# A change to a kernel

A Trainium2 kernel in raw Bass. Each change is traced through the code before it is run; then its result is given, and at the end why.

## The inputs

From the reference program:

~~~python
kernel_name = 'mk_adj_preln_d1_adj_r2_024428'
_drawn_inputs = setup_inputs
def setup_inputs(seed: int=0):
    np.random.seed(seed)
    _w = jnp.asarray
    def _rec_inputs():
        import jax
        import jax.numpy as jnp
        _gk = jax.random.key(seed)
        x = -0.0002928 + 1 * jax.random.normal(jax.random.fold_in(_gk, 1), (8, 1024, 256), jnp.float32)
        _a = jax.random.bernoulli(jax.random.fold_in(_gk, 2), 0.015625, (8, 1024, 1024))
        _a = jnp.logical_or(_a, jnp.swapaxes(_a, -1, -2))
        _a = jnp.logical_or(_a, jnp.eye(1024, dtype=bool))
        adj = _a.astype(jnp.int32)
        return (x, adj)
    x, adj = _rec_inputs()
    def _L0_gnn_setup():
        import jax, jax.numpy as jnp
        import numpy as np
        L = 3
        D = 256
        B, N = (8, 512)
        EPS = 1e-05
        def layernorm(x, gamma, beta):
            mu = jnp.mean(x, axis=-1, keepdims=True)
            var = jnp.var(x, axis=-1, keepdims=True)
            return (x - mu) * jax.lax.rsqrt(var + EPS) * gamma + beta
        key = jax.random.key(seed)
        ks = jax.random.split(key, 12)
        s = 1.0 / np.sqrt(D)
        node_features = jax.random.normal(ks[0], (B, N, D), dtype=jnp.float32)
        adjacency_matrix = jax.random.randint(ks[1], (B, N, N), 0, 2, dtype=jnp.int32)
        return {'node_features': node_features, 'adjacency_matrix': adjacency_matrix, 'attn_w': jax.random.normal(ks[2], (L, 2 * D), dtype=jnp.float32) * (1.0 / np.sqrt(2 * D)), 'attn_b': jax.random.normal(ks[3], (L,), dtype=jnp.float32) * 0.01, 'W1': jax.random.normal(ks[4], (L, D, 4 * D), dtype=jnp.float32) * s, 'b1': jnp.zeros((L, 4 * D), dtype=jnp.float32), 'W2': jax.random.normal(ks[5], (L, 4 * D, D), dtype=jnp.float32) * (1.0 / np.sqrt(4 * D)), 'b2': jnp.zeros((L, D), dtype=jnp.float32), 'g1': jnp.ones((L, D), dtype=jnp.float32), 'beta1': jnp.zeros((L, D), dtype=jnp.float32), 'g2': jnp.ones((L, D), dtype=jnp.float32), 'beta2': jnp.zeros((L, D), dtype=jnp.float32)}
    _L0_gnn_all = _L0_gnn_setup()
    _L0_gnn_in = {k: v for k, v in _L0_gnn_all.items() if k in ('attn_w', 'attn_b', 'W1', 'b1', 'W2', 'b2', 'g1', 'beta1', 'g2', 'beta2')}
    del _L0_gnn_all
    return {'x': x, 'adj': adj, 'L0_gnn_attn_w': _L0_gnn_in['attn_w'], 'L0_gnn_attn_b': _L0_gnn_in['attn_b'], 'L0_gnn_W1': _L0_gnn_in['W1'], 'L0_gnn_b1': _L0_gnn_in['b1'], 'L0_gnn_W2': _L0_gnn_in['W2'], 'L0_gnn_b2': _L0_gnn_in['b2'], 'L0_gnn_g1': _L0_gnn_in['g1'], 'L0_gnn_beta1': _L0_gnn_in['beta1'], 'L0_gnn_g2': _L0_gnn_in['g2'], 'L0_gnn_beta2': _L0_gnn_in['beta2']}
def setup_inputs(seed=0):
    import zlib
    import numpy as np
    out = dict(_drawn_inputs(seed))
    spreads = {'L0_gnn_b1': (0.0, 0.1),
     'L0_gnn_b2': (0.0, 0.1),
     'L0_gnn_g1': (1.0, 0.2),
     'L0_gnn_beta1': (0.0, 0.1),
     'L0_gnn_g2': (1.0, 0.2),
     'L0_gnn_beta2': (0.0, 0.1)}
    factors = {'L0_gnn_attn_b': 192.224}
    for name, (base, spread) in spreads.items():
        noise = np.random.default_rng([zlib.crc32(name.encode()), seed]).standard_normal(out[name].shape)
        drawn = base * np.exp(spread * noise) if base else spread * noise
        out[name] = jnp.asarray(drawn.astype(out[name].dtype))
    for name, factor in factors.items():
        out[name] = (out[name] * factor).astype(out[name].dtype)
    return out
~~~

## The kernel

This version passes the check below. Parts that the changes do not touch are left out, as marked.

~~~python
import concourse.bass as bass
from concourse import mybir
from contextlib import ExitStack
def gnn_kernel(nc, x, adj, attn_w, attn_b, W1, b1, W2, b2, g1, beta1, g2, beta2, out):
    f32, f16, bf16 = mybir.dt.float32, mybir.dt.float16, mybir.dt.bfloat16
    i32, u8 = mybir.dt.int32, mybir.dt.uint8
    ALU, ACT, AX = mybir.AluOpType, mybir.ActivationFunctionType, mybir.AxisListType
    RMAX = bass.bass_isa.ReduceOp.max
    B, N, D = x.shape
    L, F = b1.shape
    P = 128
    NT, DT, FT = N // P, D // P, F // P
    NC, CT = 2, NT // 2
    CN = CT * P
    PAIRS = B // 2
    EPS, SLOPE = 1e-5, 0.2
    OUTSIDE = -3.0e38
    PSCALE = 128.0
    WN = DT * F
    x_v = x.rearrange("b (t p) d -> b p t d", p=P)
    out_v = out.rearrange("b (t p) d -> b p t d", p=P)
    adj_v = adj.rearrange("b (t p) n -> b t p n", p=P)
    W1_v = W1.rearrange("l (c p) f -> l p c f", p=P)
    W2_v = W2.rearrange("l (c p) d -> l p c d", p=P)
    halves_dram = nc.dram_tensor("weight_halves", [L, P, 4 * WN], f16, kind="Internal").ap()
    ctx = ExitStack()
    with ctx:
        def sb(name, shape, dt):
            return ctx.enter_context(nc.sbuf_tensor(name, shape, dt))
        def sem(name):
            return ctx.enter_context(nc.semaphore(name))
        X = [sb(f"X{s}", [P, NT, D], f32) for s in range(2)]
        XH = [sb(f"XH{s}", [P, NT, D + 1], f16) for s in range(2)]
        XL = [sb(f"XL{s}", [P, NT, D], f16) for s in range(2)]
        BIAS = [sb(f"BIAS{s}", [P, NT, N], bf16) for s in range(2)]
        MASK = [sb(f"MASK{s}", [P, NT, N], u8) for s in range(2)]
        PH = sb("PH", [P, NT, N], f16)
        PL = sb("PL", [P, NT, N], f16)
        HTH = sb("HTH", [P, DT, CN], f16)
        HTL = sb("HTL", [P, DT, CN], f16)
        GR = 4
        GH = sb("GH", [P, GR, CN], f16)
        GL = sb("GL", [P, GR, CN], f16)
        WS = sb("WS", [P, 4, WN], f16)
        ER = 5
        E = sb("E", [P, ER, N], f32)
        US = sb("US", [P, N], f32)
        ADJ = sb("ADJ", [P, 2, N], i32)
        XO = sb("XO", [P, CT, D], f32)
        ROWS = sb("ROWS", [P, 6, L * D], f32)
        G1, BB, G2, BE2, WI, WJ = range(6)
        B1 = sb("B1", [P, L * FT], f32)
        GB1 = sb("GB1", [P, 2, L * DT], f32)
        AB = sb("AB", [P, L], f32)
        AB2 = sb("AB2", [P, 1], f32)
        XN = ADJ[:, :, :].bitcast(f32).rearrange("p a n -> p (a n)").rearrange("p (t d) -> p t d", d=D)
        IDF = sb("IDF", [P, P], f32)
        IDB = sb("IDB", [P, P], bf16)
        KP = 3 * 2 * NT
        SEL = sb("SEL", [KP, 2 * NT, P], bf16)
        NHALF = sb("NHALF", [P, CT], f32)
        JUNKN = sb("JUNKN", [P, N], bf16)
        JUNK = [JUNKN[:, 2 * D * i:2 * D * (i + 1)].bitcast(f32) for i in range(2)]
        DIAG = sb("DIAG", [P, P], f32)
        SI = [sb(f"SI{s}", [P, NT], f32) for s in range(2)]
        SJ = [sb(f"SJ{s}", [P, NT], f32) for s in range(2)]
        SJS = [sb(f"SJS{s}", [P, NT], f32) for s in range(2)]
        MX = sb("MX", [P, NT], f32)
        T1 = sb("T1", [P, NT], f32)
        T2 = sb("T2", [P, NT], f32)
        UV = sb("UV", [P, 2, NT], f32)
        REST = sb("REST", [P, 2, NT], f32)
        PARTW = sb("PARTW", [P, P], bf16)
        PARTS = PARTW[:, 0:KP].rearrange("p (a b c) -> p a b c", a=3, b=2)
        PT = sb("PT", [KP, P], bf16)
        RC = sb("RC", [P, NT], f32)
        BN = sb("BN", [P, NT, 6], f32)
        MV = sb("MV", [P, NT, 2], f32)
        MVB = sb("MVB", [P, NT, 2], f32)
        VE = sb("VE", [P, CT], f32)
        EPSC = sb("EPSC", [P, CT], f32)
        RS = sb("RS", [P, NT], f32)
        RSB = sb("RSB", [P, NT], f32)
        NMR = sb("NMR", [P, NT], f32)
        NMB = sb("NMB", [P, NT], f32)
        MAXES = sb("MAXES", [P, 7], f32)
        MAXED = sb("MAXED", [P, 7], f32)
        BOUND = sb("BOUND", [P, 5], f32)
        K = 10 + DT
        AW1, AW2, AH, AG, AXN, AXE, D1, D2, AB_, ABN, GS = range(11)
        LC = sb("LC", [P, L * K], f32)
        VC = sb("VC", [P, K], f32)
        SC = sb("SC", [P, K], f32)
        SB1 = sb("SB1", [P, FT], f32)
        VW = sb("VW", [P, 2, D], f32)
        AX0 = sb("AX0", [P, 1], f32)
        INV = sb("INV", [P, 5], f32)
        R = ctx.enter_context(nc.psum_tensor("R", [P, 4 * 512], f32))
        FB = [ctx.enter_context(nc.psum_tensor(f"FB{i}", [P, 512], f32)) for i in range(2)]
        AC = [ctx.enter_context(nc.psum_tensor(f"AC{i}", [P, 512], f32)) for i in range(2)]
        RU, RV = R[:, 0:N], R[:, N:2 * N]
        RT = R[:, N:N + P // 2].bitcast(bf16)
        RM = [R[:, 512 * i:512 * i + 512].bitcast(bf16) for i in range(4)]
        const_in, const_ready = sem("const_in"), sem("const_ready")
        raw_in, maxes_ready, maxed, halves_ready, halves_out = (
            sem(n) for n in ("raw_in", "maxes_ready", "maxed", "halves_ready", "halves_out"))
        w1_in, w2_in = sem("w1_in"), sem("w2_in")
        x_in = [sem(f"x_in{s}") for s in range(2)]
        adj_in = [sem(f"adj_in{i}") for i in range(2)]
        adj_used, bias_ready, mask_turned, mask_ready = (
            sem(n) for n in ("adj_used", "bias_ready", "mask_turned", "mask_ready"))
        batch_var, batch_rstd, batch_norm = sem("batch_var"), sem("batch_rstd"), sem("batch_norm")
        batch_relu, xn_in, beta_done = sem("batch_relu"), sem("xn_in"), sem("beta_done")
        batch_scored, sp_steps = sem("batch_scored"), sem("sp_steps")
        xo_in, xo_sum, out_done = sem("xo_in"), sem("xo_sum"), sem("out_done")
        acc_full, acc_free = sem("acc_full"), sem("acc_free")
        f_full, f_free = sem("f_full"), sem("f_free")
        var_ready, rstd_ready = sem("var_ready"), sem("rstd_ready")
        nmr_ready, n_ready, r_ready, scored = (
            sem(k) for k in ("nmr_ready", "n_ready", "r_ready", "scored"))
# ... lines 121 to 125 left out
        exps, e_max, u_copied = sem("exps"), sem("e_max"), sem("u_copied")
        p_f, p_hi, p_lo = sem("p_f"), sem("p_hi"), sem("p_lo")
        v_chain, a_chain, g_chain = sem("v_chain"), sem("a_chain"), sem("g_chain")
        ACC_N, FB_N = NT - 2 + 2 * NC, 2 + NC * (DT + FT)
        FULL_N, FF1_N = NT + NC, NC * (DT + FT)
        CONSTS = 11
        def h_use(c, d):
            return 2 + (DT + FT) * c + d
        def f_use(c, f):
            return 2 + (DT + FT) * c + DT + f
        WIDE = f_use(0, 4)
        def f_bank(i):
            return FB[i % 2] if i < WIDE or i % 4 < 2 else R[:, 512 * (i % 2):512 * (i % 2) + 512]
        def f_before(i):
            return (i - 2 if i < WIDE + 2 else i - 4) + 1 + 2
        VWB = E[:, 4, 0:L * D]
        FF_N = NC * FT
        def need(eng, s, v):
            if not (isinstance(v, int) and v <= 0):
                eng.wait_ge(s, v)
        def row(k, l):
            return ROWS[:, k, bass.ds(l * D, D)]
        def steps(eng, body):
            with eng.Fori(0, PAIRS) as p:
                with eng.Fori(0, L - 1) as l:
                    body(p, l, L * p + l, False)
                body(p, L - 1, L * p + (L - 1), True)
        block = ctx.enter_context(nc.Block())
        @block.sync
        def _(sp):
            for k, t in ((G1, g1), (BB, beta1), (G2, g2), (BE2, beta2)):
                sp.dma_start(ROWS[:, k, :], t.rearrange("l d -> (l d)").partition_broadcast(P)).then_inc(const_in, 16)
            sp.dma_start(VWB[:, :], b2.rearrange("l d -> (l d)").partition_broadcast(P)).then_inc(const_in, 16)
            for k, c in ((WI, 0), (WJ, D)):
                sp.dma_start(ROWS[:, k, :].rearrange("p (l d) -> p l d", l=L),
                             attn_w[:, c:c + D].partition_broadcast(P)).then_inc(const_in, 16)
            with nc.allow_non_contiguous_dma(reason="a few kilobytes of biases, once"):
                sp.dma_start(B1[:, :].rearrange("p (l f) -> p l f", l=L),
                             b1.rearrange("l (f p) -> p l f", p=P)).then_inc(const_in, 16)
                for k, t in ((0, g1), (1, beta1)):
                    sp.dma_start(GB1[:, k, :].rearrange("p (l c) -> p l c", l=L),
                                 t.rearrange("l (c p) -> p l c", p=P)).then_inc(const_in, 16)
            sp.dma_start(AB[:, :], attn_b.partition_broadcast(P)).then_inc(const_in, 16)
            def load_adj(v, b, free=0):
                for r in range(NT):
                    if r >= free:
                        need(sp, adj_used, NT * v + r - 1)
                    sp.dma_start(ADJ[:, r % 2, :], adj_v[b, r]).then_inc(adj_in[r % 2], 16)
            for l in range(L):
                need(sp, halves_ready, l)
                sp.dma_start(E[:, 0:2, :], W1_v[l]).then_inc(raw_in, 16)
                sp.dma_start(E[:, 2:4, :].rearrange("p a (c d) -> p (a c) d", d=D), W2_v[l]).then_inc(raw_in, 16)
                if l == 0:
                    for s in range(2):
                        sp.dma_start(X[s][:, :, :], x_v[s]).then_inc(x_in[s], 16)
                if l >= 1:
                    sp.wait_ge(halves_ready, l)
                    sp.dma_start(halves_dram[l - 1], (PH if l % 2 else PL)[:, :, :]).then_inc(halves_out, 16)
            sp.wait_ge(halves_ready, L)
            sp.dma_start(halves_dram[L - 1], (PH if L % 2 else PL)[:, :, :]).then_inc(halves_out, 16)
            sp.wait_ge(halves_out, 16 * L)
            for s in range(2):
                load_adj(s, s)
            def body(p, l, it, last):
                need(sp, f_free, 2 * FB_N * it + 2)
                sp.dma_start(WS[:, 0:2, :], halves_dram[bass.ds(l, 1), :, 0:2 * WN]).then_inc(w1_in, 16)
                need(sp, ff2_done, 2 * FF_N * it + GR)
                sp.dma_start(WS[:, 2:4, :], halves_dram[bass.ds(l, 1), :, 2 * WN:4 * WN]).then_inc(w2_in, 16)
                if last:
                    nxt = (p + 1) % PAIRS
                    for s in range(2):
                        sp.wait_ge(batch_scored, 2 * p + s + 2)
                        sp.sem_inc(sp_steps, 1)
                        sp.wait_ge(x_final, 2 * it + 1 + 2 * s)
                        load_adj(2 * p + s + 2, bass.ds(2 * nxt + s, 1), free=2)
                        sp.wait_ge(adj_used, NT * (2 * p + s + 3))
                        sp.dma_start(XN, x_v[bass.ds(2 * nxt + s, 1)]).then_inc(xn_in, 16)
                        for c in range(NC):
                            ts = slice(CT * c, CT * c + CT)
                            done = 2 * (2 * p + s) + c
                            sp.wait_ge(out_done, 16 * done + 16)
                            sp.dma_start(XO[:, :, :], x_v[bass.ds(2 * p + s, 1), :, ts, :]).then_inc(xo_in, 16)
                            sp.wait_ge(xo_sum, done + 1)
                            sp.dma_start(out_v[bass.ds(2 * p + s, 1), :, ts, :], XO[:, :, :]).then_inc(out_done, 16)
            sp.sem_inc(out_done, 16)
            steps(sp, body)
            sp.wait_ge(out_done, 16 * (B * NC + 1))
        @block.gpsimd
        def _(pool):
            n = [0]
            def link(ins):
                n[0] += 1
                ins.then_inc(g_chain, 1)
                pool.wait_ge(g_chain, n[0])
# ... lines 220 to 235 left out
            def rstd(mv, rs, c, ready, n_ready, done):
                pool.wait_ge(ready, n_ready)
                link(pool.tensor_tensor(VE[:, :], mv[:, CT * c:CT * c + CT, 1], EPSC[:, :], ALU.add))
                pool.tensor_tensor(rs[:, CT * c:CT * c + CT], VE[:, :], NHALF[:, :], ALU.pow).then_inc(done, 1)
                pool.wait_ge(done, n_ready)
            def spread_row(k, l):
                return row(k, l).unsqueeze(1).to_broadcast([P, CT, D])
            def batch(v):
                need(pool, batch_relu, NC * v)
                for c in range(NC):
                    rstd(MVB, RSB, c, batch_var, NC * v + c + 1, batch_rstd)
# ... lines 247 to 249 left out
            def p_lower(k, j):
                pool.wait_ge(p_hi, NT * k + j + 1)
                pool.tensor_tensor(PL[:, j, :], E[:, j % ER, :], PH[:, j, :], ALU.subtract).then_inc(p_lo, 1)
            for j in range(NT):
                p_lower(0, j)
            def body(p, l, it, last):
                pool.sem_clear(g_chain)
                n[0] = 0
                for s in range(2):
                    U = 2 * it + s
                    def affine(c, ready, n_ready, g, b, done):
                        xs = X[s][:, CT * c:CT * c + CT, :]
                        pool.wait_ge(ready, n_ready)
                        pool.sem_inc(g_chain, 1)
                        n[0] += 1
                        link(pool.tensor_tensor(xs, xs, spread_row(g, l), ALU.mult))
                        ins = pool.tensor_tensor(xs, xs, spread_row(b, l), ALU.add)
                        if done is None:
                            link(ins)
                        else:
                            ins.then_inc(done, 1)
                    def finished(c):
                        affine(c, scored, 2 * U + c + 1, G2, BE2, x_final if c == NC - 1 and not last else None)
                        if last:
                            done = 2 * (2 * p + s) + c
                            pool.wait_ge(xo_in, 16 * done + 16)
                            pool.tensor_tensor(XO[:, :, :], XO[:, :, :], X[s][:, CT * c:CT * c + CT, :],
                                               ALU.add).then_inc(xo_sum, 1)
                    rstd(MV, RS, 0, var_ready, 4 * U + 1, rstd_ready)
                    rstd(MV, RS, 1, var_ready, 4 * U + 2, rstd_ready)
                    affine(0, f_full, FF1_N * U + DT, G1, BB, r_ready)
                    for j in range(0, 4):
                        p_lower(U + 1, j)
                    rstd(MV, RS, 0, var_ready, 4 * U + 3, rstd_ready)
                    affine(1, f_full, FF1_N * U + (DT + FT) + DT, G1, BB, r_ready)
                    if last:
                        batch(2 * p + s + 2)
                    for j in range(4, 8):
                        p_lower(U + 1, j)
                    rstd(MV, RS, 1, var_ready, 4 * U + 4, rstd_ready)
                    for c in range(NC):
                        finished(c)
            steps(pool, body)
        @block.scalar
        def _(act):
            n = [0]
            def link(ins):
                n[0] += 1
                ins.then_inc(a_chain, 1)
                act.wait_ge(a_chain, n[0])
            PCOL = AB2[:, 0:1]
            def x_upper(s, k, ax):
                act.wait_ge(x_final, k + 1)
                act.activation(XH[s][:, :, D:D + 1], ax.unsqueeze(1).to_broadcast([P, NT, 1]), ACT.Copy)
                act.activation(XH[s][:, :, 0:D], X[s][:, :, :], ACT.Copy, scale=ax).then_inc(x_hi, 1)
            def batch_rows(v, rows):
                for c in range(NC):
                    act.wait_ge(batch_norm, NC * v + c + 1)
                    for t in range(CT * c, CT * c + CT):
                        ins = act.activation(rows[:, t, :], rows[:, t, :], ACT.Relu,
                                             bias=NMB[:, t:t + 1], scale=RSB[:, t:t + 1])
                    ins.then_inc(batch_relu, 1)
            def batch_mask(s, v):
                for j in range(NT):
                    act.wait_ge(mask_turned, NT * v + j + 1)
                    act.activation(MASK[s][:, j, :], RM[j % 4], ACT.Relu, bias=PCOL).then_inc(mask_ready, 1)
            def copy_u(k):
                act.wait_ge(rows_ready, 2 * k + 2)
                need(act, e_max, NT * k)
                act.activation(US[:, :], RU, ACT.Copy).then_inc(u_copied, 1)
            def exp_tile(s, k, j):
                act.wait_ge(e_max, NT * k + j + 1)
                act.activation(E[:, j % ER, :], E[:, j % ER, :], ACT.Exp, bias=SJ[s][:, j:j + 1]).then_inc(exps, 1)
            def p_upper(k, j):
                act.wait_ge(p_f, NT * k + j + 1)
                act.activation(PH[:, j, :], E[:, j % ER, :], ACT.Copy).then_inc(p_hi, 1)
            act.wait_ge(const_in, 16 * CONSTS)
            act.wait_ge(const_ready, 5)
            for v in range(2):
                batch_rows(v, X[v])
                act.wait_ge(batch_relu, NC * v + NC)
                act.sem_inc(x_final, 1)
            act.wait_ge(batch_relu, NC * 2)
            x_upper(0, 0, AX0[:, :])
            for v in range(2):
                batch_mask(v, v)
            copy_u(0)
            for js in (range(0, 4), range(4, 8)):
                for j in js:
                    exp_tile(0, 0, j)
                for j in js:
                    p_upper(0, j)
            def body(p, l, it, last):
# ... lines 343 to 347 left out
                for s in range(2):
                    U, o = 2 * it + s, 1 - s
                    def normed(c):
                        act.wait_ge(nmr_ready, 2 * U + c + 1)
                        for t in range(CT * c, CT * c + CT):
                            ins = act.activation(X[s][:, t, :], X[s][:, t, :], ACT.Identity,
                                                 bias=NMR[:, t:t + 1], scale=RS[:, t:t + 1])
                        ins.then_inc(n_ready, 1)
                    def ht_upper(c, d):
                        act.wait_ge(f_full, FF1_N * U + (DT + FT) * c + d + 1)
                        act.activation(HTH[:, d, :], f_bank(h_use(c, d))[:, :], ACT.Copy,
                                       scale=SC[:, GS + d:GS + d + 1]).then_inc(ht_hi, 1)
                    def gelu(c, f):
                        k = FT * c + f
                        act.wait_ge(f_full, FF1_N * U + (DT + FT) * c + DT + f + 1)
                        fb = f_bank(f_use(c, f))
                        link(act.activation(fb[:, :], fb[:, :], ACT.Gelu,
                                            bias=SB1[:, f:f + 1], scale=SC[:, D1:D1 + 1]))
                        act.wait_ge(ff2_done, FF_N * U + k + 1)
                        act.activation(GH[:, k % GR, :], fb[:, :], ACT.Copy,
                                       scale=SC[:, AG:AG + 1]).then_inc(g_hi, 1)
# ... lines 369 to 393 left out
                    for j in range(4, 8):
                        exp_tile(o, U + 1, j)
                    gelu(1, 3)
                    for j in range(4, 8):
                        p_upper(U + 1, j)
                        gelu(1, j)
                    if last:
                        batch_rows(2 * p + s + 2, XN)
                        batch_mask(s, 2 * p + s + 2)
                        act.wait_ge(xo_sum, 2 * (2 * p + s) + 2)
                        act.wait_ge(batch_relu, NC * (2 * p + s + 3))
                        act.activation(X[s][:, :, :], XN, ACT.Copy).then_inc(x_final, 1)
            steps(act, body)
        @block.tensor
        def _(pe):
            def turn_parts(k, half, masks):
                pe.wait_ge(parts_ready, 2 * k + half + 1)
                if half == 0:
                    need(pe, e_max, NT * k)
                    if not (isinstance(k, int) and k == 0):
                        pe.wait_ge(f_free, FB_N * (k - 1) + 2)
                    need(pe, mask_ready, masks)
                pe.transpose(RT, PARTW[:, :], IDB[:, :]).then_inc(parts_turned, 1)
            def spread(k, half):
                pe.wait_ge(turned_ready, 2 * k + half + 1)
                for q in range(2 * NT if half else NT):
                    ins = pe.matmul(R[:, q * P:(q + 1) * P], SEL[:, q, :], PT[:, :], start=True, stop=True)
                ins.then_inc(rows_ready, 1)
            def batch_mask(s, v, k):
                pe.wait_ge(bias_ready, NT * v + NT)
                for j in range(NT):
                    if j == 0:
                        need(pe, e_max, NT * k)
                        if not isinstance(k, int):
                            pe.wait_ge(f_free, FB_N * (k - 1) + 2)
                    need(pe, mask_ready, NT * v + j - 3)
                    for r in range(NT):
                        ins = pe.transpose(RM[j % 4][:, r * P:(r + 1) * P], BIAS[s][:, r, j * P:(j + 1) * P],
                                           IDB[:, :])
                    ins.then_inc(mask_turned, 1)
            pe.wait_ge(const_ready, 5)
            pe.wait_ge(const_in, 16 * CONSTS)
            for l in range(L):
                pe.wait_ge(raw_in, 32 * (l + 1))
                for f in range(FT):
                    for d in range(DT):
                        ins = pe.matmul(FB[0][:, f:f + 1], E[:, d, f * P:(f + 1) * P],
                                        GB1[:, 1, DT * l + d:DT * l + d + 1], start=(d == 0), stop=(d == DT - 1))
                ins.then_inc(beta_done, 1)
            for v in range(2):
                batch_mask(v, v, 0)
            for half in range(2):
                turn_parts(0, half, NT * 2)
                spread(0, half)
            def body(p, l, it, last):
                for s in range(2):
                    U = 2 * it + s
                    def attend(t):
# ... lines 452 to 456 left out
                        if t < 2:
                            pe.wait_ge(f_free, FB_N * U + t + 1)
                        else:
                            pe.wait_ge(acc_free, ACC_N * U + t - 1)
# ... lines 461 to 469 left out
                    def turn_h(c, d):
                        if d == 0:
                            pe.wait_ge(n_ready, 2 * U + c + 1)
                        i = h_use(c, d)
                        pe.wait_ge(f_free, FB_N * U + f_before(i))
                        for t in range(CT):
                            ins = pe.transpose(f_bank(i)[:, t * P:(t + 1) * P],
                                               X[s][:, CT * c + t, d * P:(d + 1) * P], IDF[:, :])
                        ins.then_inc(f_full, 1)
                    def first(c, f):
                        if f == 0:
                            pe.wait_ge(ht_hi, 4 * U + 2 * c + 2)
                            if s == 0 and c == 0:
                                pe.wait_ge(w1_in, 16 * it + 16)
                        i = f_use(c, f)
                        if WIDE + 2 <= i < WIDE + 4:
                            pe.wait_ge(u_copied, U + 2)
                        else:
                            pe.wait_ge(f_free, FB_N * U + max(f_before(i), f_use(c, 0) + 2))
                        for d in range(DT):
                            cols = slice(d * F + f * P, d * F + (f + 1) * P)
                            hh, hl = HTH[:, d, :], HTL[:, d, :]
                            pe.matmul(f_bank(i)[:, :], WS[:, 0, cols], hh, start=(d == 0), stop=False)
                            pe.matmul(f_bank(i)[:, :], WS[:, 0, cols], hl, start=False, stop=False)
                            ins = pe.matmul(f_bank(i)[:, :], WS[:, 1, cols], hh, start=False, stop=(d == DT - 1))
                        ins.then_inc(f_full, 1)
                    def second(c, f):
                        k = FT * c + f
                        if f == 0:
                            pe.wait_ge(acc_free, ACC_N * U + NT + 2 * c)
                            if s == 0 and c == 0:
                                pe.wait_ge(w2_in, 16 * it + 16)
                        pe.wait_ge(g_hi, FF_N * U + k + 1)
                        pe.wait_ge(f_free, FB_N * U + f_use(c, f) + 3)
                        wh, wl = (WS[:, a, f * D:(f + 1) * D] for a in (2, 3))
                        for t in (range(CT) if f < FT - 1 else (1, 0, 3, 2)):
                            ac = AC[t // 2][:, (t % 2) * D:(t % 2 + 1) * D]
                            gh, gl = (g[:, k % GR, t * P:(t + 1) * P] for g in (GH, GL))
                            pe.matmul(ac, gh, wh, start=(f == 0 and t % 2 == 0), stop=False,
                                      skip_group_check=not (f == 0 and t % 2 == 0))
                            pe.matmul(ac, gh, wl, start=False, stop=False, skip_group_check=True)
                            end = f == FT - 1 and t % 2 == 0
                            ins = pe.matmul(ac, gl, wh, start=False, stop=end, skip_group_check=not end)
                            if f == FT - 1 and t == 0:
                                ins.then_inc(acc_full, 1)
                        ins.then_inc(ff2_done, 1)
# ... lines 516 to 535 left out
                        first(0, f)
                        second(0, f - 2)
                    turn_h(1, 0)
                    second(0, FT - 2)
                    turn_h(1, 1)
                    second(0, FT - 1)
                    for f in range(FT):
                        first(1, f)
                        if f >= 2:
                            second(1, f - 2)
                    second(1, FT - 2)
                    second(1, FT - 1)
                    if last:
                        batch_mask(s, 2 * p + s + 2, U + 2)
            steps(pe, body)
        @block.vector
        def _(dve):
            n = [0]
            def mark(ins):
                n[0] += 1
                ins.then_inc(v_chain, 1)
                return n[0]
            def after(m):
                dve.wait_ge(v_chain, m)
            def link(ins):
                after(mark(ins))
            def split_parts():
                link(dve.tensor_copy(PARTS[:, 0], UV[:, :, :]))
                link(dve.tensor_tensor(REST[:, :, :], UV[:, :, :], PARTS[:, 0], ALU.subtract))
                link(dve.tensor_copy(PARTS[:, 1], REST[:, :, :]))
                link(dve.tensor_tensor(REST[:, :, :], REST[:, :, :], PARTS[:, 1], ALU.subtract))
                dve.tensor_copy(PARTS[:, 2], REST[:, :, :]).then_inc(parts_ready, 1)
            def node_parts(s, k):
                need(dve, parts_turned, 2 * k)
                link(dve.tensor_copy(UV[:, 0, :], SJ[s][:, :]))
                split_parts()
            def turned(k, half):
                dve.wait_ge(parts_turned, 2 * k + half + 1)
                dve.tensor_copy(PT[:, :], RT[0:KP, :]).then_inc(turned_ready, 1)
            def row_max(s, k, t):
                link(dve.tensor_tensor_reduce(JUNKN[:, :], RU, BIAS[s][:, t, :], 1.0, OUTSIDE, ALU.add, ALU.max,
                                              MX[:, t:t + 1]))
            def row_parts(s, k, ab):
                link(dve.tensor_scalar(T1[:, :], SI[s][:, :], ab, None, ALU.add))
                link(dve.tensor_tensor(T2[:, :], T1[:, :], MX[:, :], ALU.add))
                link(dve.scalar_tensor_tensor(T2[:, :], T2[:, :], SLOPE, T2[:, :], ALU.mult, ALU.max))
                dve.tensor_tensor(UV[:, 0, :], T1[:, :], T2[:, :], ALU.subtract)
                link(dve.scalar_tensor_tensor(UV[:, 1, :], T1[:, :], SLOPE, T2[:, :], ALU.mult, ALU.subtract))
                split_parts()
            def larger(s, k, j):
                if j == 0:
                    dve.wait_ge(u_copied, k + 1)
                if j == 0 or j >= ER:
                    dve.wait_ge(p_lo, NT * k + ER + max(j - ER + 1, 0))
                dve.scalar_tensor_tensor(E[:, j % ER, :], RV, SJS[s][:, j:j + 1], US[:, :], ALU.add,
                                         ALU.max).then_inc(e_max, 1)
            def masked(s, k, j):
                dve.wait_ge(exps, NT * k + j + 1)
                dve.scalar_tensor_tensor(E[:, j % ER, :], E[:, j % ER, :], 1.0, MASK[s][:, j, :], ALU.min,
                                         ALU.mult).then_inc(p_f, 1)
            def scores(s, t, rows, used):
                for k, to in ((0, SI), (1, SJ)):
                    if used[k]:
                        after(used[k])
                    used[k] = mark(dve.tensor_tensor_reduce(JUNK[k], rows[:, t, :], VW[:, k, :], 1.0, 0.0, ALU.mult,
                                                            ALU.add, to[s][:, t:t + 1]))
            def scores_end(s, c, done=None):
                after(n[0])
                cs = slice(CT * c, CT * c + CT)
                ins = dve.tensor_scalar(SJS[s][:, cs], SJ[s][:, cs], SLOPE - 1.0, None, ALU.mult)
                if done is None:
                    link(ins)
                else:
                    ins.then_inc(done, 1)
            def node_scores(s, c, rows, done=None):
                used = [n[0], n[0]]
                for t in range(CT * c, CT * c + CT):
                    scores(s, t, rows, used)
                scores_end(s, c, done)
            def x_lower(s, k, ax):
                dve.wait_ge(x_hi, k + 1)
                dve.scalar_tensor_tensor(XL[s][:, :, :], X[s][:, :, :], ax, XH[s][:, :, 0:D],
                                         ALU.mult, ALU.subtract).then_inc(x_lo, 1)
            def batch_bias(s, v, r):
                dve.wait_ge(adj_in[r % 2], 16 * (NT // 2) * v + 16 * (r // 2 + 1))
                link(dve.tensor_scalar(BIAS[s][:, r, :], ADJ[:, r % 2, :], 0.0, OUTSIDE, ALU.is_le, ALU.mult))
                blk = slice(r * P, (r + 1) * P)
                dve.tensor_tensor(DIAG[:, :], ADJ[:, r % 2, blk], IDF[:, :], ALU.add).then_inc(adj_used, 1)
                dve.wait_ge(adj_used, NT * v + r + 1)
                dve.tensor_scalar(BIAS[s][:, r, blk], DIAG[:, :], 0.0, OUTSIDE, ALU.is_le,
                                  ALU.mult).then_inc(bias_ready, 1)
            def batch_stats(v, rows):
                for c in range(NC):
                    ts = range(CT * c, CT * c + CT)
                    for t in ts:
                        m = mark(dve.bn_stats(BN[:, t, :], rows[:, t, :]))
                    after(m)
                    for t in ts:
                        ins = dve.bn_aggr(MVB[:, t, :], BN[:, t, :])
                    ins.then_inc(batch_var, 1)
                need(dve, batch_relu, NC * v)
                for c in range(NC):
                    cs = slice(CT * c, CT * c + CT)
                    dve.wait_ge(batch_rstd, NC * v + c + 1)
                    dve.scalar_tensor_tensor(NMB[:, cs], MVB[:, cs, 0], -1.0, RSB[:, cs], ALU.mult,
                                             ALU.mult).then_inc(batch_norm, 1)
            def batch_scores(s, v, rows):
                for c in range(NC):
                    dve.wait_ge(batch_relu, NC * v + c + 1)
                    node_scores(s, c, rows, batch_scored if c == NC - 1 else None)
# ... lines 646 to 656 left out
            for l in range(L):
# ... lines 658 to 661 left out
                def at(k, l=l):
                    return LC[:, K * l + k:K * l + k + 1]
                def biggest(k, src):
                    return dve.tensor_reduce(MAXES[:, k:k + 1], src, AX.X, ALU.max, apply_absolute_value=True)
# ... lines 666 to 701 left out
                ST = PL if l % 2 else PH
# ... lines 703 to 744 left out
            def body(p, l, it, last):
# ... lines 746 to 750 left out
                for s in range(2):
# ... lines 752 to 754 left out
                    def stats(t, attend=False):
                        if attend:
                            if t < 2:
                                dve.wait_ge(f_free, FB_N * U + t + 3)
                            else:
                                dve.wait_ge(acc_free, ACC_N * U + t + 1)
                        return mark(dve.bn_stats(BN[:, t, :], X[s][:, t, :]))
                    def aggregate(t, m):
                        after(m)
                        ins = dve.bn_aggr(MV[:, t, :], BN[:, t, :])
                        if t % CT == CT - 1:
                            ins.then_inc(var_ready, 1)
                    def attended(t):
                        ac = (FB if t < 2 else AC)[t % 2]
                        dve.wait_ge(acc_full, FULL_N * U + t + 1)
                        m = mark(dve.reciprocal(RC[:, t:t + 1], ac[:, D:D + 1]))
                        b = stats(t - 1, True) if t % CT else None
                        after(m)
                        dve.scalar_tensor_tensor(X[s][:, t, :], ac[:, 0:D], RC[:, t:t + 1], X[s][:, t, :],
                                                 ALU.mult, ALU.add).then_inc(f_free if t < 2 else acc_free, 1)
                        if b:
                            aggregate(t - 1, b)
                        if t % CT == CT - 1:
                            aggregate(t, stats(t, True))
                    def shift(c):
                        cs = slice(CT * c, CT * c + CT)
                        dve.wait_ge(rstd_ready, 4 * U + c + 1)
                        dve.scalar_tensor_tensor(NMR[:, cs], MV[:, cs, 0], -1.0, RS[:, cs], ALU.mult,
                                                 ALU.mult).then_inc(nmr_ready, 1)
                    def ht_lower(c, d):
                        dve.wait_ge(ht_hi, 4 * U + 2 * c + d + 1)
                        dve.scalar_tensor_tensor(HTL[:, d, :], f_bank(h_use(c, d))[:, :], VC[:, GS + d:GS + d + 1],
                                                 HTH[:, d, :], ALU.mult, ALU.subtract).then_inc(f_free, 1)
                    def gelu_lower(c, f):
                        g = FT * c + f
                        dve.wait_ge(g_hi, FF_N * U + g + 1)
                        dve.scalar_tensor_tensor(GL[:, g % GR, :], f_bank(f_use(c, f))[:, :], VC[:, AG:AG + 1],
                                                 GH[:, g % GR, :], ALU.mult, ALU.subtract).then_inc(f_free, 1)
                    def fed(c):
                        dve.wait_ge(r_ready, 2 * U + c + 1)
                        for q in range(CT):
                            t = CT * c + q
                            if q == 0:
                                dve.wait_ge(acc_full, FULL_N * U + NT + c + 1)
                            if q == 2:
                                dve.wait_ge(ff2_done, FF_N * U + FT * (c + 1) + GR)
                            ins = dve.scalar_tensor_tensor(X[s][:, t, :], AC[q // 2][:, (q % 2) * D:(q % 2 + 1) * D],
                                                           VC[:, D2:D2 + 1], X[s][:, t, :], ALU.mult, ALU.add)
                            if q % 2:
                                ins.then_inc(acc_free, 1)
                    def fed_stats(c):
                        dve.wait_ge(acc_free, ACC_N * U + NT + 2 * c + 2)
                        ms = [stats(CT * c + q) for q in range(CT)]
                        for q in range(CT):
                            aggregate(CT * c + q, ms[q])
                    def tail_rows(c):
                        dve.wait_ge(rstd_ready, 4 * U + 3 + c)
                        for t in range(CT * c, CT * c + CT):
                            ins = dve.tensor_scalar(X[s][:, t, :], X[s][:, t, :], MV[:, t, 0:1], RS[:, t:t + 1],
                                                    ALU.subtract, ALU.mult)
                            if t < CT * c + CT - 1 or not last:
                                at = mark(ins)
                            else:
                                ins.then_inc(scored, 1)
                        return [0 if last else at, 0 if last else at]
                    def tail_scores(t, used):
                        if not last:
                            scores(s, t, X[s], used)
                            if t % CT == CT - 1:
                                scores_end(s, t // CT, scored)
                    node_parts(o, k)
                    attended(0)
                    attended(1)
                    attended(2)
                    turned(k, 0)
                    attended(3)
                    dve.wait_ge(rows_ready, 2 * k + 1)
# ... lines 832 to 851 left out
                    gelu_lower(0, 3)
                    dve.wait_ge(mask_ready, NT * (2 * p + 2) + (NT if last and s else 0))
                    shift(1)
                    larger(o, k, 0)
                    gelu_lower(0, 4)
                    larger(o, k, 1)
                    larger(o, k, 2)
                    larger(o, k, 3)
                    masked(o, k, 0)
                    masked(o, k, 1)
                    gelu_lower(0, 5)
                    gelu_lower(0, 6)
                    masked(o, k, 2)
                    gelu_lower(0, 7)
                    ht_lower(1, 0)
                    ht_lower(1, 1)
                    masked(o, k, 3)
                    fed(0)
                    gelu_lower(1, 0)
                    larger(o, k, 4)
                    gelu_lower(1, 1)
                    larger(o, k, 5)
                    gelu_lower(1, 2)
                    larger(o, k, 6)
                    larger(o, k, 7)
                    fed_stats(0)
                    x_lower(o, k, VC[:, AXN:AXN + 1] if s else VC[:, AXE:AXE + 1])
                    masked(o, k, 4)
                    used = tail_rows(0)
                    if last:
                        for r in range(NT):
                            batch_bias(s, 2 * p + s + 2, r)
                        dve.wait_ge(xn_in, 16 * (2 * p + s + 1))
                        batch_stats(2 * p + s + 2, XN)
                    masked(o, k, 5)
                    gelu_lower(1, 3)
                    masked(o, k, 6)
                    gelu_lower(1, 4)
                    masked(o, k, 7)
                    tail_scores(0, used)
                    gelu_lower(1, 5)
                    tail_scores(1, used)
                    tail_scores(2, used)
                    gelu_lower(1, 6)
                    tail_scores(3, used)
                    gelu_lower(1, 7)
                    fed(1)
                    fed_stats(1)
                    used = tail_rows(1)
                    for t in range(CT, NT):
                        tail_scores(t, used)
                    if last:
                        batch_scores(s, 2 * p + s + 2, XN)
            steps(dve, body)
_INS = ['x', 'adj', 'L0_gnn_attn_w', 'L0_gnn_attn_b', 'L0_gnn_W1', 'L0_gnn_b1', 'L0_gnn_W2', 'L0_gnn_b2',
        'L0_gnn_g1', 'L0_gnn_beta1', 'L0_gnn_g2', 'L0_gnn_beta2']
_OUTS = [((8, 1024, 256), 'float32')]
def kernel(**inputs):
    import numpy as _np
# ... lines 911 to 915 left out
    for name in _INS:
        a = _np.ascontiguousarray(inputs[name])
        arrays[f"in_{name}_dram"] = a
        args.append(nc.dram_tensor(f"in_{name}_dram", a.shape, _mybir.dt.from_np(a.dtype), kind="ExternalInput").ap())
    for i, (shape, dtype) in enumerate(_OUTS):
        dt = _mybir.dt.from_np(_np.dtype(dtype))
        args.append(nc.dram_tensor(f"out_{i}_dram", shape, dt, kind="ExternalOutput").ap())
# ... lines 923 to 927 left out
~~~

## The check

Each version is built for the chip and then run in the instruction-level simulator with its race detector on. The run must end, and the outputs must be finite and agree with the reference within bounds. A version can fail by a data race, a semaphore race, a deadlock, NaN or inf, wrong values, a read of memory that it has not written, or a refusal by the build. The simulator fills memory that was never written with NaN and refuses most reads of bytes that still belong to an earlier tile.

## Change 1, to the kernel above

~~~diff
--- before.py
+++ after.py
@@ -100,7 +100,7 @@
         AC = [ctx.enter_context(nc.psum_tensor(f"AC{i}", [P, 512], f32)) for i in range(2)]
         RU, RV = R[:, 0:N], R[:, N:2 * N]
         RT = R[:, N:N + P // 2].bitcast(bf16)
-        RM = [R[:, 512 * i:512 * i + 512].bitcast(bf16) for i in range(4)]
+        RM = [R[:, N + 512 * i:N + 512 * i + 512].bitcast(bf16) for i in range(2)]
         const_in, const_ready = sem("const_in"), sem("const_ready")
         raw_in, maxes_ready, maxed, halves_ready, halves_out = (
             sem(n) for n in ("raw_in", "maxes_ready", "maxed", "halves_ready", "halves_out"))
@@ -282,13 +282,15 @@
                         p_lower(U + 1, j)
                     rstd(MV, RS, 0, var_ready, 4 * U + 3, rstd_ready)
                     affine(1, f_full, FF1_N * U + (DT + FT) + DT, G1, BB, r_ready)
-                    if last:
-                        batch(2 * p + s + 2)
                     for j in range(4, 8):
                         p_lower(U + 1, j)
+                    if last:
+                        finished(0)
+                        batch(2 * p + s + 2)
                     rstd(MV, RS, 1, var_ready, 4 * U + 4, rstd_ready)
-                    for c in range(NC):
-                        finished(c)
+                    if not last:
+                        finished(0)
+                        finished(1)
             steps(pool, body)
         @block.scalar
         def _(act):
@@ -309,10 +311,10 @@
                         ins = act.activation(rows[:, t, :], rows[:, t, :], ACT.Relu,
                                              bias=NMB[:, t:t + 1], scale=RSB[:, t:t + 1])
                     ins.then_inc(batch_relu, 1)
-            def batch_mask(s, v):
-                for j in range(NT):
+            def batch_mask(s, v, js):
+                for j in js:
                     act.wait_ge(mask_turned, NT * v + j + 1)
-                    act.activation(MASK[s][:, j, :], RM[j % 4], ACT.Relu, bias=PCOL).then_inc(mask_ready, 1)
+                    act.activation(MASK[s][:, j, :], RM[j % 2], ACT.Relu, bias=PCOL).then_inc(mask_ready, 1)
             def copy_u(k):
                 act.wait_ge(rows_ready, 2 * k + 2)
                 need(act, e_max, NT * k)
@@ -332,7 +334,7 @@
             act.wait_ge(batch_relu, NC * 2)
             x_upper(0, 0, AX0[:, :])
             for v in range(2):
-                batch_mask(v, v)
+                batch_mask(v, v, range(NT))
             copy_u(0)
             for js in (range(0, 4), range(4, 8)):
                 for j in js:
@@ -397,9 +399,10 @@
                     for j in range(4, 8):
                         p_upper(U + 1, j)
                         gelu(1, j)
+                        if last:
+                            batch_mask(s, 2 * p + s + 2, range(2 * j - 8, 2 * j - 6))
                     if last:
                         batch_rows(2 * p + s + 2, XN)
-                        batch_mask(s, 2 * p + s + 2)
                         act.wait_ge(xo_sum, 2 * (2 * p + s) + 2)
                         act.wait_ge(batch_relu, NC * (2 * p + s + 3))
                         act.activation(X[s][:, :, :], XN, ACT.Copy).then_inc(x_final, 1)
@@ -419,18 +422,14 @@
                 for q in range(2 * NT if half else NT):
                     ins = pe.matmul(R[:, q * P:(q + 1) * P], SEL[:, q, :], PT[:, :], start=True, stop=True)
                 ins.then_inc(rows_ready, 1)
-            def batch_mask(s, v, k):
-                pe.wait_ge(bias_ready, NT * v + NT)
-                for j in range(NT):
-                    if j == 0:
-                        need(pe, e_max, NT * k)
-                        if not isinstance(k, int):
-                            pe.wait_ge(f_free, FB_N * (k - 1) + 2)
-                    need(pe, mask_ready, NT * v + j - 3)
-                    for r in range(NT):
-                        ins = pe.transpose(RM[j % 4][:, r * P:(r + 1) * P], BIAS[s][:, r, j * P:(j + 1) * P],
-                                           IDB[:, :])
-                    ins.then_inc(mask_turned, 1)
+            def batch_mask(s, v, k, j):
+                if j == 0:
+                    pe.wait_ge(bias_ready, NT * v + NT)
+                    need(pe, e_max, NT * k)
+                need(pe, mask_ready, NT * v + j - 1)
+                for r in range(NT):
+                    ins = pe.transpose(RM[j % 2][:, r * P:(r + 1) * P], BIAS[s][:, r, j * P:(j + 1) * P], IDB[:, :])
+                ins.then_inc(mask_turned, 1)
             pe.wait_ge(const_ready, 5)
             pe.wait_ge(const_in, 16 * CONSTS)
             for l in range(L):
@@ -441,7 +440,8 @@
                                         GB1[:, 1, DT * l + d:DT * l + d + 1], start=(d == 0), stop=(d == DT - 1))
                 ins.then_inc(beta_done, 1)
             for v in range(2):
-                batch_mask(v, v, 0)
+                for j in range(NT):
+                    batch_mask(v, v, 0, j)
             for half in range(2):
                 turn_parts(0, half, NT * 2)
                 spread(0, half)
@@ -539,14 +539,14 @@
                     second(0, FT - 2)
                     turn_h(1, 1)
                     second(0, FT - 1)
-                    for f in range(FT):
-                        first(1, f)
+                    for f in range(FT + 2):
+                        if f < FT:
+                            first(1, f)
                         if f >= 2:
                             second(1, f - 2)
-                    second(1, FT - 2)
-                    second(1, FT - 1)
-                    if last:
-                        batch_mask(s, 2 * p + s + 2, U + 2)
+                        if last and f >= 6:
+                            for j in range(2 * f - 12, 2 * f - 10):
+                                batch_mask(s, 2 * p + s + 2, U + 2, j)
             steps(pe, body)
         @block.vector
         def _(dve):
@@ -822,6 +822,9 @@
                             scores(s, t, X[s], used)
                             if t % CT == CT - 1:
                                 scores_end(s, t // CT, scored)
+                    def new_bias(r):
+                        if last:
+                            batch_bias(s, 2 * p + s + 2, r)
                     node_parts(o, k)
                     attended(0)
                     attended(1)
@@ -859,9 +862,12 @@
                     larger(o, k, 3)
                     masked(o, k, 0)
                     masked(o, k, 1)
+                    x_lower(o, k, VC[:, AXN:AXN + 1] if s else VC[:, AXE:AXE + 1])
                     gelu_lower(0, 5)
+                    new_bias(0)
                     gelu_lower(0, 6)
                     masked(o, k, 2)
+                    new_bias(1)
                     gelu_lower(0, 7)
                     ht_lower(1, 0)
                     ht_lower(1, 1)
@@ -874,33 +880,43 @@
                     gelu_lower(1, 2)
                     larger(o, k, 6)
                     larger(o, k, 7)
+                    masked(o, k, 4)
+                    new_bias(2)
                     fed_stats(0)
-                    x_lower(o, k, VC[:, AXN:AXN + 1] if s else VC[:, AXE:AXE + 1])
-                    masked(o, k, 4)
-                    used = tail_rows(0)
-                    if last:
-                        for r in range(NT):
-                            batch_bias(s, 2 * p + s + 2, r)
-                        dve.wait_ge(xn_in, 16 * (2 * p + s + 1))
-                        batch_stats(2 * p + s + 2, XN)
+                    new_bias(3)
                     masked(o, k, 5)
                     gelu_lower(1, 3)
+                    used = tail_rows(0)
+                    new_bias(4)
                     masked(o, k, 6)
                     gelu_lower(1, 4)
+                    new_bias(5)
+                    new_bias(6)
                     masked(o, k, 7)
                     tail_scores(0, used)
                     gelu_lower(1, 5)
+                    new_bias(7)
                     tail_scores(1, used)
                     tail_scores(2, used)
                     gelu_lower(1, 6)
                     tail_scores(3, used)
                     gelu_lower(1, 7)
+                    if last:
+                        dve.wait_ge(xn_in, 16 * (2 * p + s + 1))
+                        batch_stats(2 * p + s + 2, XN)
                     fed(1)
                     fed_stats(1)
                     used = tail_rows(1)
                     for t in range(CT, NT):
                         tail_scores(t, used)
                     if last:
+                        dve.wait_ge(scored, 2 * U + 2)
+                        xs = X[s][:, CT:NT, :]
+                        for k_row in (G2, BE2):
+                            link(dve.tensor_tensor(xs, xs, row(k_row, l).unsqueeze(1).to_broadcast([P, CT, D]),
+                                                   ALU.mult if k_row == G2 else ALU.add))
+                        dve.wait_ge(xo_in, 16 * (2 * (2 * p + s) + 2))
+                        dve.tensor_tensor(XO[:, :, :], XO[:, :, :], xs, ALU.add).then_inc(xo_sum, 1)
                         batch_scores(s, 2 * p + s + 2, XN)
             steps(dve, body)
 _INS = ['x', 'adj', 'L0_gnn_attn_w', 'L0_gnn_attn_b', 'L0_gnn_W1', 'L0_gnn_b1', 'L0_gnn_W2', 'L0_gnn_b2',
~~~

### Trace

1. The hunks in order.
- `RM` shrinks from four views over all of `R` to two, over columns N..N+1023 (R's banks 2 and 3, those of `RV`).
- Pool, `last`: `finished(0)` and then `batch` come after the p_lower loop for j 4..7. The pool's `finished(1)` stays only when not last.
- Act: `batch_mask` takes `js` and uses `RM[j % 2]`. The prologue passes `range(NT)`. In the last body it runs two blocks after each `gelu(1, j)`, j = 4..7.
- PE: `batch_mask` takes one j, waits `mask_ready` at NT*v+j-1, and drops the `f_free` wait. The prologue loops over j. The body places it at f = 6..9.
- Vector: `new_bias(r)` is scattered, `x_lower` moves up, `masked(4)`, `masked(5)` and `tail_rows(0)` move, and `batch_stats` moves after `gelu_lower(1, 7)`.
- Vector, last: the c=1 affine with G2/BE2, then the add into `XO` with `xo_sum`.

2. PSUM, two `RM` slots. Does slot reuse race? Block j overwrites block j-2, and the wait is `mask_ready >= 8v + j - 1`, the count after block j-2. For v=0, j=2 it is 1, after block 0. For v=1, j=0 it is 7, after v=0's j=6. For v=1, j=7 it is 14, after j=5. Two 1-bank slots hold 1024 bf16 each, exactly 2 KiB. PE writing j+1 and ScalarE reading j use different banks, so there is no collision. Closed by the `mask_ready` line.

3. The dropped `f_free` wait guarded R's banks 0 and 1. `f_bank` gives out `R[:, 512 * (i % 2):...]`, banks 0 and 1 only, so the new masks do not meet FF1 tiles. `RV` must be dead: `need(pe, e_max, NT * k)` with k = U+2 means 8(U+2). The prologue gives 8 and body U adds the eight `larger(o, U+1, j)`, so the count is reached exactly when the last `larger` of this body completes. That reader of `RV` is closed.

4. `BIAS[s]` is now rewritten earlier. Could PE still be transposing the old batch 2p+s? Vector waits `mask_ready >= NT * (2 * p + 2)` after `gelu_lower(0, 3)`, before `new_bias(0)`. At p=0 that is 16, both prologue batches read out. `row_max` is on vector itself and, in a body, concerns slot o where its call is hidden. No conflict is visible in the printed lines.

5. Vector's new X work. `xs = X[s][:, CT:NT, :]` follows `dve.wait_ge(scored, 2 * U + 2)`, reached by `tail_rows(1)` on the last t. The two tensor_tensors are linked. All operands are SBUF and start at partition 0. The pool no longer touches c=1 when last. `xo_in` at 16*(2(2p+s)+2) is the second XO load, which sync issues after the first store completes (`out_done`). The act copy to X[s] waits for `xo_sum` 2(2p+s)+2, so it follows vector's add. These counts agree.

6. Does moving `finished(0)` before `batch` block the pool? It needs `scored` 2U+1, from `tail_rows(0)`, and `xo_in`, whose load follows `adj_used` 8(2p+s+3), thus all eight `new_bias`. Vector waits on the pool's `batch_rstd` only after `gelu_lower(1, 7)`, by which time all eight are issued. This part is consistent, provided vector gets that far.

7. Moved `tail_rows(0)` and `masked(4)`/`masked(5)`. `masked(5)` waits for `exps` 8k+6. Act's `exp_tile` 5 needs `e_max` 8k+6, and `larger(5)` to `larger(7)` are already issued. `larger(5)` needs the first p_lower of k, which the pool can run after `masked(0)`. Pool's rstd at 4U+3 follows from `fed_stats(0)`. No cycle here. `x_lower` waits for `x_hi` k+1, whose x_upper call lies in left-out act lines, so its new place cannot be settled.

8. Mask interleaving, run at the first last body: p=0, l=2, it=2, s=0, U=4, v=2. Act's printed loop is:
`p_upper(U + 1, j)`, `gelu(1, j)`, `batch_mask(s, 2 * p + s + 2, range(2 * j - 8, 2 * j - 6))`.
For j=4 it is gelu(1,4), then masks 0 and 1. Mask 0 waits `mask_turned >= 8*2 + 1 = 17`. Only for j=5 does act issue gelu(1,5).

9. Who makes `mask_turned` 17? PE at f=6: first(1,6), second(1,4), then batch_mask j=0. It has `pe.wait_ge(bias_ready, NT * v + NT)`, that is 24, all eight BIAS rows of v=2. The prologue's two batches give 16, so new_bias(0) to new_bias(7) must all have completed.

10. Where is `new_bias(7)` on vector? The order is `tail_scores(0, used)`, `gelu_lower(1, 5)`, `new_bias(7)`. `gelu_lower(1, 5)` has g = 13 and waits `g_hi >= 16*4 + 14 = 78`. `g_hi` rises once per gelu call in order, and gelu(1,4) brings it to 77. Value 78 needs gelu(1,5).

11. Is there an escape from that cycle? Vector waits for `g_hi` 78, act must issue gelu(1,5), act waits for `mask_turned` 17, PE waits for `bias_ready` 24, and vector has reached only 23. Each engine's waits stand in its own program order, so later gelus cannot pass. Could a hidden gelu(1,5) precede? Act prints gelu(1,3) and then the loop for 4..7, each f once. Could an initial offset on `g_hi` help? PE's `second` waits for `FF_N * U + k + 1` as the data guard of tile k, so there is none. `bias_ready` likewise guards v=0 at exactly 8. Nothing turns this cycle aside.

12. Can PE even reach f=6? first(1,6) has i=20 and f_before 19, the release of use 16, `gelu_lower(1, 2)`. second(1,4) needs `g_hi` 77 and the release by `gelu_lower(1, 4)`. Both precede the stuck point. So all engines advance to it and stop. Before the change, vector made every row right after `tail_rows(0)` and act read masks after gelu(1,7), so no such cycle was closed.

13. Earlier failures? Bodies l = 0 and 1 contain no masks. Their changes are `x_lower` and the moved vector calls, and for these the printed lines show no race. The allocations do not grow. The `x_lower` uncertainty, if it bites, is also a wait that never clears. The certain fault is the four-step cycle in the first last body. The forecast is a hang there: `gelu_lower(1, 5)` stands before `new_bias(7)` while act puts masks 0 and 1 before gelu(1,5).

Verdict before the run: it deadlocks (chance of passing: 3 in 100).

### Result

The version deadlocked.

~~~text
DeadlockException: Deadlock detected!
simulate(): machine quiescent with 10 timeline(s) still parked — deadlock:
  Core 0: DVE waits for ACT, ACT waits for PE, PE waits for DVE.
  The program has branches, so an instruction said to be still to come may never run.
  Core 0: DVE is stuck at I-7279 (TensorScalarPtr, kernel.py:791): g_hi (Sem139) is 77 and must be >= 78. ACT I-1126 (Activation, kernel.py:369) adds 1 on each pass of its loop, and ACT is stuck in that loop at I-1811; 63 more instructions would add to it.
  Core 0: ACT is stuck at I-1811 (Activation, kernel.py:317): mask_turned (Sem115) is 16 and must be >= 17. PE I-4595 (Matmult, kernel.py:431) would add 1, but comes 9 instructions after I-4583, where PE is stuck; 15 more instructions would add to it.
  Core 0: PE is stuck at I-4583 (RegisterAlu, just before kernel.py:431): bias_ready (Sem114) is 23 and must be >= 24. DVE I-7123 (TensorScalarPtr, kernel.py:625) adds 1 on each pass of its loop, and DVE is stuck in that loop at I-7279; 15 more instructions would add to it.
  Core 0: SP is stuck at I-7954 (FusedRegOps, just before kernel.py:202): adj_used (Sem113) i
~~~

## Trying a fix

Steps 8 to 11 found this fault. DVE at `gelu_lower(1, 5)` has `g_hi` 77 of 78, ACT at mask 0 has `mask_turned` 16 of 17, and PE has `bias_ready` 23 of 24. `new_bias(7)` must therefore precede that gelu_lower. The SP line is cut.

~~~diff
--- before.py
+++ after.py
@@ -895,6 +895,6 @@
                     masked(o, k, 7)
                     tail_scores(0, used)
+                    new_bias(7)
                     gelu_lower(1, 5)
-                    new_bias(7)
                     tail_scores(1, used)
                     tail_scores(2, used)
~~~

Row 7 needs only its `adj_in` load, which follows `adj_used` for row 5, so `bias_ready` reaches 24 without `gelu(1, 5)`. PE then turns masks 0 and 1. Each later pair needs only `gelu_lower(1, 5)`, `gelu_lower(1, 6)` or `gelu_lower(1, 7)`, whose gelu stands before that pair on ACT. No count changes. The risk is a fault in the end of the last body, which the first run never reached, such as the `XO` handover or `batch_stats`. Chance of passing: 86 in 100.

The patched version passed the check.

The run confirms the swap: the ring is gone and no later fault showed at the end of the last body. The patched version was not run on a chip. It cures the fault; row 7 is no longer left until after `gelu_lower(1, 5)`. "must therefore precede" is too strong, since ACT could take masks 0 and 1 after `gelu(1, 5)`. "needs only" omits `mask_ready` and the `gelu_lower(1, 3)` that `first(1, 7)` awaits.

## Why change 1 failed

The deciding rule comes from the code: each engine issues its own waits in program order, and a batch count is complete only with its last increment. Before the change Vector made all the rows right after `tail_rows(0)`, and ScalarE read the masks only after `gelu(1, 7)`, so within one pass over `s` no gelu stood behind a mask. A chip would hang too, since the Trainium skill's page on debugging hangs names unsatisfiable semaphore waits as a cause; this was not run.

The trace in hindsight. The forecast of the trace was right, and steps 8 to 11 decided it. Step 12's counts also hold: `first(1, 6)` is use 20 and waits for `f_free` at `FB_N * U + 19`, given by `gelu_lower(1, 2)`, and `second(1, 4)` waits for `FB_N * U + 21`, given by `gelu_lower(1, 4)`. The 19 and the 21 each include a constant 2 beyond the releases of this pass over `s`.

One sentence of step 5 is false as written. When `last` holds the pool no longer calls `finished(1)`, but its `affine(1, ...)` with `G1` and `BB` still writes the c=1 half of `X[s]`. That write comes before `r_ready`, for which Vector waits in `fed(1)`, so the new affine on Vector still follows it.

Step 7 left the early `x_lower` open because its `x_hi` producer stands in left-out lines. The patched version keeps that placement and passed, so the simulator met no hang there. It also keeps the two-slot `RM`, the dropped `f_free` wait and Vector's new affine of steps 2, 3 and 5, with no fault reported; no run tested any of these alone.

To carry over. When work is interleaved into several engines' in-order queues, take each wait for a full batch count and check that the engine that gives the last increment issues it before any wait of its own that depends on what the engines held up by that count, directly or through others, do afterwards.
